# A change to a kernel

A Trainium2 kernel in raw Bass. Each change is traced through the code before it is run; then its result is given, and at the end why.

## The reference

~~~python
import numpy as np
import jax
import jax.numpy as jnp
def _softmax(x, axis=-1):
    return jax.nn.softmax(x, axis=axis)
def _gelu(x):
    return jax.nn.gelu(x, approximate=True)
def _silu(x):
    return jax.nn.silu(x)
def _sigmoid(x):
    return jax.nn.sigmoid(x)
def _layernorm(x, axis=-1, eps=1e-5):
    m = jnp.mean(x, axis=axis, keepdims=True)
    v = jnp.var(x, axis=axis, keepdims=True)
    return (x - m) / jnp.sqrt(v + eps)
def _scatter_add(tgt, idx, src, axis=0):
    return tgt.at[idx].add(src)
def _segment_sum(src, seg, n):
    return jax.ops.segment_sum(src, seg, n)
kernel_name = 'mk_adj_preln_d1_adj_512_4799a3'
def setup_inputs(seed: int = 0):
    np.random.seed(seed)
    _w = jnp.asarray
    def _rec_inputs():
        import jax
        import jax.numpy as jnp
        _gk = jax.random.key(seed)
        x = -0.0002928 + 1 * jax.random.normal(jax.random.fold_in(_gk, 1), (8192, 512), jnp.float32)
        _a = jax.random.bernoulli(jax.random.fold_in(_gk, 2), 0.000488281, (8192, 8192))
        _a = jnp.logical_or(_a, jnp.swapaxes(_a, -1, -2))
        _a = jnp.logical_or(_a, jnp.eye(8192, dtype=bool))
        _af = _a.astype(jnp.float32)
        _af = _af * jax.random.uniform(jax.random.fold_in(_gk, 3), (8192, 8192), jnp.float32, 0.05, 5.41998)
        adj = _af
        return x, adj
    x, adj = _rec_inputs()
    def _L0_gnn_setup():
        import jax, jax.numpy as jnp
        import numpy as np
        N = 8192
        D = 512
        EPS = 1e-12
        key = jax.random.key(seed)
        k1, k2 = jax.random.split(key)
        cur = jax.random.normal(k1, (N, D), dtype=jnp.float32)
        incidence_m = jax.random.normal(k2, (N, N), dtype=jnp.float32)
        return {'cur': cur, 'incidence_m': incidence_m}
    _L0_gnn_all = _L0_gnn_setup()
    _L0_gnn_in = {k: v for k, v in _L0_gnn_all.items() if k in ()}
    del _L0_gnn_all
    return {
        "x": x,
        "adj": adj,
    }
def reference(x, adj):
    import jax
    import jax.numpy as jnp
    def _L0_gnn_ref(cur, incidence_m):
        import jax, jax.numpy as jnp
        import numpy as np
        N = 8192
        D = 512
        EPS = 1e-12
        mask = incidence_m > 0
        head = jax.lax.stop_gradient(mask.astype(incidence_m.dtype))
        head = head / jnp.maximum(jnp.sqrt(jnp.sum(head * head, axis=-1, keepdims=True)), EPS)
        inc = incidence_m + head
        edge_fea = inc @ cur
        edge_degree = jnp.sum(inc, axis=-1, keepdims=True)
        return edge_fea / edge_degree
    h = jnp.maximum(_layernorm(x, axis=-1), 0.0)
    x = x + _L0_gnn_ref(h, adj)
    return x
_drawn_inputs = setup_inputs
def setup_inputs(seed=0):
    import zlib
    import numpy as np
    out = dict(_drawn_inputs(seed))
    spreads = {}
    factors = {}
    for name, (base, spread) in spreads.items():
        noise = np.random.default_rng([zlib.crc32(name.encode()), seed]).standard_normal(out[name].shape)
        drawn = base * np.exp(spread * noise) if base else spread * noise
        out[name] = jnp.asarray(drawn.astype(out[name].dtype))
    for name, factor in factors.items():
        out[name] = (out[name] * factor).astype(out[name].dtype)
    return out
~~~

## The kernel

This version passes the check below. Parts that the changes do not touch are left out, as marked.

~~~python
import concourse.bass as bass
from concourse import mybir
from contextlib import ExitStack
P = 128
def add_graph_layer(nc, x, adj, out):
    fp32 = mybir.dt.float32
    bf16 = mybir.dt.bfloat16
    u32 = mybir.dt.uint32
    u16 = mybir.dt.uint16
    ALU = mybir.AluOpType
    ACT = mybir.ActivationFunctionType
    AX = mybir.AxisListType
    N, D = x.shape
    TILES = N // P
    EPS_NORM = 1e-5
    EPS_HEAD = 1e-12
    SEGS = 8
    SEG = N // SEGS
    CAND = 8 * SEGS
    QUARTERS = 4
    QCOLS = N // QUARTERS
    SEGS_Q = SEGS // QUARTERS
    SLOTS = 24
    BIAS = 128
    TOP = BIAS + N - 1
    OWN = 11
    SPILL = SLOTS - OWN
    FAR = 1000.0
    GROUPS = [(0, 6), (6, OWN)]
    ROWS = 4
    LN = N // (P * ROWS)
    KB = N // P
    HCH = 8
    NCH = KB // HCH
# ... lines 35 to 38 left out
    ctx = ExitStack()
    with ctx:
        def sb(name, shape, dt):
            return ctx.enter_context(nc.sbuf_tensor(name, shape, dt))
        def sem(name):
            return ctx.enter_context(nc.semaphore(name))
        h = nc.dram_tensor("h_scratch", [N, D], fp32, kind="Internal").ap()
        h_ln = h.rearrange("(c p j) d -> c p j d", p=P, j=ROWS)
        h_blk = h.rearrange("(c k p) d -> c p k d", p=P, k=HCH)
        A = sb("adj_tile", [P, 2, N], fp32)
        G = sb("gathered", [P, 2, OWN + 1, D], fp32)
        diag = sb("diag", [P, 2, OWN, P], fp32)
        ident = sb("ident", [P, P], fp32)
# ... lines 52 to 60 left out
        srt = sb("sorted_keys", [P, 2, SLOTS], u32)
        idx = sb("slot_column", [P, 2, SLOTS], u32)
# ... lines 63 to 65 left out
        incn = sb("slot_inc_normed", [P, 2, SLOTS], fp32)
        cnt = sb("count", [P, 2], fp32)
# ... lines 68 to 78 left out
        late_all = sb("late_spill", [P, TILES], fp32)
        negf = sb("negative_flags", [P, QUARTERS * TILES], fp32)
        negs = sb("negative_quarters", [P, TILES], fp32)
        over = sb("overfull", [P, TILES], fp32)
        slotno = sb("slot_number", [P, SPILL], fp32)
        spillno = sb("spill_number", [P, SPILL], fp32)
        lane = sb("lane_number", [P, P], fp32)
        tri = sb("lanes_before", [P, P], fp32)
        spilln = sb("spill_count", [P, 2], fp32)
        miss = sb("spill_miss", [P, SPILL], fp32)
        place = sb("spill_place", [P, SPILL], fp32)
        onehot = sb("spill_onehot", [P, SPILL, P], fp32)
        pay = sb("spill_payload", [P, SPILL, 3], fp32)
        spidx = sb("spill_column", [P, 2], u32)
        W = sb("spill_matrix", [P, 2, P], fp32)
        tnum = sb("tile_number", [1, TILES], fp32)
        badm = sb("bad_rows", [P, TILES], fp32)
# ... lines 96 to 115 left out
        acc = [ctx.enter_context(nc.psum_tensor(f"acc{b}", [P, D], fp32)) for b in range(2)]
        poff = ctx.enter_context(nc.psum_tensor("poff", [P, 512], fp32))
        pspill = ctx.enter_context(nc.psum_tensor("pspill", [P, 512], fp32))
        ptr = [ctx.enter_context(nc.psum_tensor(f"ptr{b}", [P, 512], fp32)) for b in range(2)]
        pdense = ctx.enter_context(nc.psum_tensor("pdense", [P, D], fp32))
# ... lines 121 to 136 left out
        count_ready = sem("count_ready")
# ... lines 138 to 140 left out
        sort = sem("sort")
        unpacked = sem("unpacked")
        spill_counted = sem("spill_counted")
        spill_offset = sem("spill_offset")
        place_step = sem("place_step")
        place_ready = sem("place_ready")
        pay_ready = sem("pay_ready")
        onehot_ready = sem("onehot_ready")
        spill_moved = sem("spill_moved")
        spidx_ready = sem("spidx_ready")
        w_ready = sem("w_ready")
        bad_marked = sem("bad_marked")
# ... lines 153 to 157 left out
        gathered = [[sem(f"gathered{b}{g}") for g in range(len(GROUPS) + 1)] for b in range(2)]
        acc_ready = sem("acc_ready")
# ... lines 160 to 175 left out
        def hold(eng, signal, value):
            eng.wait_ge(signal, value)
            eng.sem_inc(passed, 1)
        RANKED = 1
        ROUNDS = SLOTS // 8
        top = [[2 + 4 * r + half for half in range(2)] for r in range(ROUNDS)]
        drop = [[4 + 4 * r + half for half in range(2)] for r in range(ROUNDS - 1)]
        SORT = top[-1][1]
        def sorted_(i, b, n):
            return i * (2 * SORT) + (b * SORT + n)
        block = ctx.enter_context(nc.Block())
        LAST = TILES // 2 - 1
        @block.sync
        def _(sp):
            def ln_load(i, b):
                sp.dma_start(xin[:, b], x_ln[i * 4 + b]).then_inc(ln_loaded[b], 16)
            def ln_store(i, b):
                sp.wait_ge(ln_done, i * 4 + b + 1)
                sp.dma_start(h_ln[i * 4 + b], hst[:, b % 2]).then_inc(h_stored[b], 16)
            def load_tile(i, b):
                for q in range(QUARTERS):
                    hold(sp, idx_found, i * (2 * SEGS) + (b - 2) * SEGS + (q + 1) * SEGS_Q)
                    sp.wait_ge(negs_checked, i * (2 * QUARTERS) + (b - 2) * QUARTERS + q + 1)
                    sp.dma_start(A[:, b, q * QCOLS:(q + 1) * QCOLS],
                                 adj_t[i * 2 + b, :, q * QCOLS:(q + 1) * QCOLS]).then_inc(adj_loaded[b][q], 16)
            def load_x(i, b):
                sp.dma_start(xres[:, b], x_t[i * 2 + b]).then_inc(x_loaded[b], 16)
            def store_tile(i, b):
                hold(sp, out_ready, i * 2 + b + 1)
                sp.dma_start(out_t[i * 2 + b], osb[:, b]).then_inc(out_stored[b], 16)
            for b in range(4):
                ln_load(0, b)
            def ln_chunks(first, end):
                with sp.Fori(first, end) as i:
                    for b in range(4):
                        ln_store(i - 1, b)
                        ln_load(i, b)
            def load_quarter(b, q):
                sp.dma_start(A[:, b, q * QCOLS:(q + 1) * QCOLS],
                             adj_t[b, :, q * QCOLS:(q + 1) * QCOLS]).then_inc(adj_loaded[b][q], 16)
# ... lines 216 to 258 left out
        def _(pool):
            steps = [0]
            def step(ins):
                steps[0] += 1
                ins.then_inc(const_step, 1)
                pool.wait_ge(const_step, steps[0])
            step(nc.gpsimd.memset(ident[:], 0.0))
            step(nc.gpsimd.affine_select(out=ident[:], in_=ident[:], compare_op=ALU.not_equal, fill=1.0,
# ... lines 267 to 273 left out
            step(nc.gpsimd.iota(slotno[:], pattern=[[1, SPILL]], base=OWN, channel_multiplier=0,
                                allow_small_or_imprecise_dtypes=True))
            step(nc.gpsimd.iota(spillno[:], pattern=[[1, SPILL]], base=0, channel_multiplier=0,
                                allow_small_or_imprecise_dtypes=True))
            step(nc.gpsimd.iota(lane[:], pattern=[[1, P]], base=0, channel_multiplier=0,
                                allow_small_or_imprecise_dtypes=True))
            step(nc.gpsimd.iota(pay[:, :, 1], pattern=[[0, SPILL]], base=0, channel_multiplier=1,
                                allow_small_or_imprecise_dtypes=True))
# ... lines 282 to 284 left out
            pool.sem_inc(consts_set, 1)
            nc.gpsimd.memset(G[:, 0], 0.0).then_inc(zeroed, 1)
            nc.gpsimd.memset(G[:, 1], 0.0).then_inc(zeroed, 1)
            pool.wait_ge(zeroed, 2)
            for b in range(4):
                pool.wait_ge(h_stored[b], 16 * (LN // 4))
            def gather(b, s, column, done):
                nc.gpsimd.indirect_dma_start(
                    out=G[:, b, s, :], out_offset=None, in_=h[:, :],
                    in_offset=bass.IndirectOffsetOnAxis(ap=column, axis=0),
                    bounds_check=N - 1, oob_is_err=False).then_inc(done, 16)
            def gather_tile(i, b, first=False):
                if not first:
                    pool.wait_ge(acc_ready, i * 2 + b - 1)
                hold(pool, unpacked, i * 6 + b * 3 + 3)
                for s in range(OWN):
                    if s == 3:
                        hold(pool, place_ready, i * 4 + b * 2 + 2)
                        for k in range(SPILL):
                            last = nc.gpsimd.tensor_scalar(onehot[:, k], lane[:], place[:, k:k + 1], None,
                                                           ALU.is_equal)
                        last.then_inc(onehot_ready, 1)
                    gather(b, s, idx[:, b, s:s + 1], gathered[b][0 if s < GROUPS[0][1] else 1])
                hold(pool, spidx_ready, i * 2 + b + 1)
                gather(b, OWN, spidx[:, b:b + 1], gathered[b][2])
# ... lines 310 to 315 left out
        def _(act):
            def ln_sqrt(i, b):
                act.wait_ge(ln_var, i * 4 + b + 1)
                nc.scalar.activation(sd[:, b % 2], ve[:, b % 2], ACT.Sqrt).then_inc(ln_root, 1)
            def ln_apply(i, b, first=False):
                act.wait_ge(ln_scaled, i * 4 + b + 1)
                if not first or b >= 2:
                    act.wait_ge(h_stored[(b + 2) % 4], i * 16 + 16 * (b >= 2))
                for j in range(ROWS):
                    last = nc.scalar.activation(hst[:, b % 2, j], xin[:, b, j], ACT.Relu,
                                                bias=nb[:, b % 2, j:j + 1], scale=rs[:, b % 2, j:j + 1])
                last.then_inc(ln_done, 1)
# ... lines 328 to 331 left out
            def check(i, b, q, first=False):
                if not first:
                    act.wait_ge(negs_checked, i * (2 * QUARTERS) + b * QUARTERS + q - 1)
                act.wait_ge(adj_loaded[b][q], i * 16 + 16)
                nc.scalar.activation(junk[:, q % 2], A[:, b, q * QCOLS:(q + 1) * QCOLS], ACT.Relu, scale=-1.0,
                                     accum_out=neg_all[:, bass.ds(i * (2 * QUARTERS) + (b * QUARTERS + q), 1)]
                                     ).then_inc(negs_checked, 1)
            def keys16(b, half):
                return keys[:, b, half].bitcast(u16).rearrange("p (c h) -> p c h", h=2)
            cv16 = [cv[:, b].bitcast(u16).rearrange("p (c h) -> p c h", h=2) for b in range(2)]
            def heads(i, b, first=False):
                act.wait_ge(vals_found, i * (2 * SEGS) + (b + 1) * SEGS)
                if not first:
                    act.wait_ge(full_ready, i * 4 + b * 2 - 2)
                nc.scalar.activation(sign[:, b], cv[:, b], ACT.Sign,
                                     accum_out=cnt[:, b:b + 1]).then_inc(count_ready, 1)
                for half in range(2):
                    nc.scalar.activation(keys16(b, half)[:, :, 0], cv16[b][:, :, 1 - half],
                                         ACT.Copy).then_inc(halves_ready, 1)
                act.wait_ge(count_ready, i * 2 + b + 1)
                nc.scalar.activation(spilln[:, b:b + 1], cnt[:, b:b + 1], ACT.Relu,
                                     bias=minus_own[:]).then_inc(spill_counted, 1)
                nc.scalar.activation(root[:, b:b + 1], cnt[:, b:b + 1], ACT.Sqrt).then_inc(root_ready, 1)
                nc.scalar.activation(signf[:, b], cv[:, b, 7::8], ACT.Sign,
                                     accum_out=full_all[:, bass.ds(i * 2 + b, 1)]).then_inc(full_ready, 1)
                nc.scalar.activation(cnt_all[:, bass.ds(i * 2 + b, 1)], cnt[:, b:b + 1],
                                     ACT.Copy).then_inc(full_ready, 1)
            def unpack(i, b):
                act.wait_ge(sort, sorted_(i, b, SORT))
                v16 = val[:, b].bitcast(u16).rearrange("p (s h) -> p s h", h=2)
                s16 = [srt[:, half].bitcast(u16).rearrange("p (s h) -> p s h", h=2) for half in range(2)]
                nc.scalar.activation(idx[:, b], s16[0][:, :, 1], ACT.Copy, bias=float(TOP),
                                     scale=-1.0).then_inc(unpacked, 1)
                nc.scalar.activation(v16[:, :, 1], s16[0][:, :, 0], ACT.Copy).then_inc(unpacked, 1)
                nc.scalar.activation(v16[:, :, 0], s16[1][:, :, 0], ACT.Copy).then_inc(unpacked, 1)
                act.wait_ge(unpacked, i * 6 + b * 3 + 3)
                nc.scalar.activation(pay[:, :, 0], idx[:, b, OWN:], ACT.Copy).then_inc(pay_ready, 1)
            def diag_tile(i, b, first=False):
                act.wait_ge(inc_ready, i * 2 + b + 1)
                nc.scalar.activation(pay[:, :, 2], incn[:, b, OWN:], ACT.Copy).then_inc(pay_ready, 1)
                if not first:
                    act.wait_ge(acc_ready, i * 2 + b - 1)
                for lo, hi in GROUPS:
                    for s in range(lo, hi):
                        last = nc.scalar.activation(diag[:, b, s], ident[:], ACT.Copy, scale=incn[:, b, s:s + 1])
                    last.then_inc(diag_ready, 1)
            def spill_columns(i, b):
                act.wait_ge(spill_moved, i * 2 + b + 1)
                nc.scalar.activation(spidx[:, b:b + 1], pspill[:, 0:1], ACT.Copy).then_inc(spidx_ready, 1)
            def finish_tile(i, b):
                act.wait_ge(acc_ready, i * 2 + b + 1)
                nc.scalar.activation(osb[:, b], acc[b][:], ACT.Copy).then_inc(out_ready, 1)
            def period(t, t1, t2, first=False):
                if t:
                    for q in range(QUARTERS):
                        check(*t, q, first=False)
                if t2:
                    spill_columns(*t2)
                if t:
                    heads(*t, first=first)
                if t1:
                    unpack(*t1)
                    diag_tile(*t1, first=not t2 or t2 is True)
                if t2:
                    finish_tile(*t2)
            with act.Fori(1, LN // 8) as i:
# ... lines 398 to 407 left out
            period((0, 1), (0, 0), None, first=True)
# ... lines 409 to 414 left out
            spill_columns(LAST, 1)
            finish_tile(LAST, 1)
            act.wait_ge(list_ready, 1)
            n = act.value_load(badnu[0:1, 0:1], min_val=0, max_val=TILES)
            with act.If(n > 0):
                with act.Fori(0, n) as j:
                    act.wait_ge(d_count, j + 1)
                    nc.scalar.activation(drt[:], dcnt[:], ACT.Sqrt).then_inc(d_root, 1)
        @block.vector
        def _(dve):
            LNS = ROWS + ROWS + 1
# ... lines 426 to 447 left out
            def find_values(i, b, g):
                if g % SEGS_Q == 0:
                    hold(dve, adj_loaded[b][g // SEGS_Q], i * 16 + 16)
                nc.vector.max(out=cv[:, b, 8 * g:8 * g + 8],
                              in_=A[:, b, g * SEG:(g + 1) * SEG]).then_inc(vals_found, 1)
            def find_places(i, b, g):
                hold(dve, vals_found, i * (2 * SEGS) + b * SEGS + g + 1)
                nc.vector.max_index(out=ci[:, b, 8 * g:8 * g + 8], in_max=cv[:, b, 8 * g:8 * g + 8],
                                    in_values=A[:, b, g * SEG:(g + 1) * SEG]).then_inc(idx_found, 1)
            def rank_all(i, b):
                dve.wait_ge(idx_found, i * (2 * SEGS) + (b + 1) * SEGS)
                nc.vector.scalar_tensor_tensor(
                    out=rank0[:].rearrange("p (s e) -> p s e", e=8),
                    in0=ci[:, b].rearrange("p (s e) -> p s e", e=8),
                    scalar=-1.0, in1=segtab[:].unsqueeze(2).broadcast_to([P, SEGS, 8]),
                    op0=ALU.mult, op1=ALU.add).then_inc(rank_step, 1)
            def rank_keys(i, b):
                dve.wait_ge(rank_step, i * 2 + b + 1)
                dve.wait_ge(halves_ready, i * 4 + b * 2 + 2)
                k16 = keys[:, b].bitcast(u16).rearrange("p l (c h) -> p l c h", h=2)
                nc.vector.scalar_tensor_tensor(
                    out=k16[:, :, :, 1], in0=cv[:, b].unsqueeze(1).broadcast_to([P, 2, CAND]), scalar=0.0,
                    in1=rank0[:].unsqueeze(1).broadcast_to([P, 2, CAND]),
                    op0=ALU.is_gt, op1=ALU.mult).then_inc(sort, 1)
            def take_top(i, b, r):
                for half in range(2):
                    hold(dve, sort, sorted_(i, b, drop[r - 1][half] if r else RANKED))
                    nc.vector.max(out=srt[:, half, 8 * r:8 * r + 8].bitcast(fp32),
                                  in_=keys[:, b, half].bitcast(fp32)).then_inc(sort, 1)
            def drop_top(i, b, r):
                for half in range(2):
                    k = keys[:, b, half].bitcast(fp32)
                    hold(dve, sort, sorted_(i, b, top[r][half]))
                    nc.vector.match_replace(out=k, in_to_replace=srt[:, half, 8 * r:8 * r + 8].bitcast(fp32),
                                            in_values=k, imm_value=0.0).then_inc(sort, 1)
            WEIGH = 5
            def weigh_1(i, b):
                dve.wait_ge(unpacked, i * 6 + b * 3 + 3)
                nc.vector.tensor_scalar(pos[:], val[:, b].bitcast(fp32), 0.0, None, ALU.is_gt).then_inc(weigh, 1)
                dve.wait_ge(root_ready, i * 2 + b + 1)
                nc.vector.tensor_scalar(rootc[:], root[:, b:b + 1], EPS_HEAD, None, ALU.max).then_inc(weigh, 1)
            def weigh_2(i, b):
                dve.wait_ge(weigh, i * (2 * WEIGH) + (b * WEIGH + 2))
                nc.vector.reciprocal(head[:], rootc[:]).then_inc(weigh, 1)
            def weigh_3(i, b):
                dve.wait_ge(weigh, i * (2 * WEIGH) + (b * WEIGH + 3))
                nc.vector.scalar_tensor_tensor(out=inc[:], in0=pos[:], scalar=head[:], in1=val[:, b].bitcast(fp32),
                                               op0=ALU.mult, op1=ALU.add, accum_out=deg[:]).then_inc(weigh, 1)
            def weigh_4(i, b):
                dve.wait_ge(weigh, i * (2 * WEIGH) + (b * WEIGH + 4))
                nc.vector.reciprocal(rdeg[:], deg[:]).then_inc(weigh, 1)
            def weigh_5(i, b):
                dve.wait_ge(weigh, i * (2 * WEIGH) + (b * WEIGH + 5))
                nc.vector.tensor_scalar(incn[:, b], inc[:], rdeg[:], None, ALU.mult).then_inc(inc_ready, 1)
            def place_1(i, b):
                dve.wait_ge(count_ready, i * 2 + b + 1)
                nc.vector.tensor_scalar(miss[:], slotno[:], cnt[:, b:b + 1], FAR,
                                        ALU.is_ge, ALU.mult).then_inc(place_step, 1)
            def place_2(i, b):
                dve.wait_ge(spill_offset, i * 2 + b + 1)
                nc.vector.tensor_scalar(late_all[:, bass.ds(i * 2 + b, 1)], spilln[:, b:b + 1], poff[:, 0:1],
                                        float(P) + 0.5, ALU.add, ALU.is_gt).then_inc(place_ready, 1)
                dve.wait_ge(place_step, i * 2 + b + 1)
                nc.vector.scalar_tensor_tensor(out=place[:], in0=spillno[:], scalar=poff[:, 0:1], in1=miss[:],
                                               op0=ALU.add, op1=ALU.add).then_inc(place_ready, 1)
            def spill_matrix(i, b):
                dve.wait_ge(spidx_ready, i * 2 + b + 1)
                nc.vector.tensor_scalar(W[:, b], lane[:], pspill[:, 1:2], pspill[:, 2:3],
                                        ALU.is_equal, ALU.mult).then_inc(w_ready, 1)
            def period(t, t1, t2):
                for g in range(SEGS):
                    if t:
                        find_values(*t, g)
                    if t1:
                        if g == 0:
                            rank_all(*t1)
                        if g == 1:
                            rank_keys(*t1)
                            place_1(*t1)
                        if g >= 2 and g < 7 and g % 2 == 0:
                            take_top(*t1, (g - 2) // 2)
                        if g >= 2 and g < 6 and g % 2 == 1:
                            drop_top(*t1, (g - 2) // 2)
                    if t2 and g == 7:
                        spill_matrix(*t2)
                for g in range(SEGS):
                    if t:
                        find_places(*t, g)
                    if t1:
                        if g == 0:
                            weigh_1(*t1)
                            place_2(*t1)
                        if g == 1:
                            weigh_2(*t1)
                        if g == 2:
                            weigh_3(*t1)
                        if g == 3:
                            weigh_4(*t1)
                        if g == 4:
                            weigh_5(*t1)
# ... lines 548 to 558 left out
            period((0, 1), (0, 0), None)
            with dve.Fori(1, TILES // 2) as i:
                period((i, 0), (i - 1, 1), (i - 1, 0))
                period((i, 1), (i, 0), (i - 1, 1))
            period(None, (LAST, 1), (LAST, 0))
            spill_matrix(LAST, 1)
            steps = [0]
            def step(ins):
                steps[0] += 1
                ins.then_inc(list_step, 1)
                dve.wait_ge(list_step, steps[0])
            dve.wait_ge(negs_checked, TILES * QUARTERS)
            step(nc.vector.tensor_scalar(negf[:], neg_all[:], 0.0, None, ALU.not_equal))
            step(nc.vector.tensor_reduce(negs[:], negf[:].rearrange("p (t q) -> p t q", q=QUARTERS),
# ... lines 573 to 579 left out
            dve.wait_ge(place_ready, TILES * 2)
            nc.vector.tensor_tensor(badm[:], over[:], late_all[:], ALU.add).then_inc(bad_marked, 1)
# ... lines 582 to 586 left out
            for r in range(TILES // 8):
                e = slice(8 * r, 8 * r + 8)
                step(nc.vector.max(out=badl[:, e], in_=badk[:]))
                step(nc.vector.match_replace(out=badk[:], in_to_replace=badl[:, e], in_values=badk[:],
                                             imm_value=0.0))
            nc.vector.tensor_scalar(badu[:], badl[:], -1.0, 0.0, ALU.add, ALU.max).then_inc(list_ready, 1)
            dve.wait_ge(list_ready, 1)
            n = dve.value_load(badnu[0:1, 0:1], min_val=0, max_val=TILES)
            D_STEPS = 3
            with dve.If(n > 0):
                with dve.Fori(0, n) as j:
# ... lines 598 to 617 left out
                    nc.vector.scalar_tensor_tensor(out=osb[:, 0], in0=pdense[:], scalar=drd[:], in1=xres[:, 0],
                                                   op0=ALU.mult, op1=ALU.add).then_inc(d_out, 1)
        @block.tensor
        def _(pe):
            pe.wait_ge(consts_set, 1)
            def offsets(i, b):
                pe.wait_ge(spill_counted, i * 2 + b + 1)
                nc.tensor.matmul(poff[:, 0:1], tri[:], spilln[:, b:b + 1], start=True, stop=True).then_inc(spill_offset, 1)
            def move_spill(i, b):
                pe.wait_ge(pay_ready, i * 4 + b * 2 + 2)
                pe.wait_ge(onehot_ready, i * 2 + b + 1)
                for k in range(SPILL):
                    last = nc.tensor.matmul(pspill[:, 0:3], onehot[:, k], pay[:, k], start=(k == 0),
                                            stop=(k == SPILL - 1))
                last.then_inc(spill_moved, 1)
            def product(i, b, first=False):
                if not first:
                    pe.wait_ge(out_ready, i * 2 + b - 1)
                pe.wait_ge(x_loaded[b], i * 16 + 16)
                nc.tensor.matmul(acc[b][:], ident[:], xres[:, b], start=True, stop=False)
                for g, (lo, hi) in enumerate(GROUPS):
                    pe.wait_ge(diag_ready, i * (2 * len(GROUPS)) + b * len(GROUPS) + g + 1)
                    pe.wait_ge(gathered[b][g], i * (16 * (hi - lo)) + 16 * (hi - lo))
                    for s in range(lo, hi):
                        nc.tensor.matmul(acc[b][:], diag[:, b, s], G[:, b, s], start=False, stop=False)
                pe.wait_ge(w_ready, i * 2 + b + 1)
                pe.wait_ge(gathered[b][len(GROUPS)], i * 16 + 16)
                nc.tensor.matmul(acc[b][:], W[:, b], G[:, b, OWN], start=False, stop=True).then_inc(acc_ready, 1)
            offsets(0, 0)
            move_spill(0, 0)
            for b in range(2):
                offsets((b + 1) // 2, (b + 1) % 2)
                product(0, b, first=True)
                move_spill((b + 1) // 2, (b + 1) % 2)
            with pe.Fori(1, LAST) as i:
                for b in range(2):
                    i1, b1 = (i, 1) if b == 0 else (i + 1, 0)
                    offsets(i1, b1)
                    product(i, b)
                    move_spill(i1, b1)
            offsets(LAST, 1)
            product(LAST, 0)
            move_spill(LAST, 1)
            product(LAST, 1)
            pe.wait_ge(bad_marked, 1)
            nc.tensor.matmul(poff[0:1, 0:TILES], ones[:], badm[:], start=True, stop=True).then_inc(bad_summed, 1)
            pe.wait_ge(list_ready, 1)
            n = pe.value_load(badnu[0:1, 0:1], min_val=0, max_val=TILES)
            with pe.If(n > 0):
                with pe.Fori(0, n) as j:
                    pe.wait_ge(d_inc, j + 1)
                    for k in range(KB + 1):
                        if k < KB:
# ... lines 671 to 681 left out
_INS = ['x', 'adj']
_OUTS = [((8192, 512), 'float32')]
def kernel(**inputs):
# ... lines 685 to 690 left out
    for name in _INS:
        a = _np.ascontiguousarray(inputs[name])
        arrays[f"in_{name}_dram"] = a
        args.append(nc.dram_tensor(f"in_{name}_dram", a.shape, _mybir.dt.from_np(a.dtype), kind="ExternalInput").ap())
    for i, (shape, dtype) in enumerate(_OUTS):
        dt = _mybir.dt.from_np(_np.dtype(dtype))
        args.append(nc.dram_tensor(f"out_{i}_dram", shape, dt, kind="ExternalOutput").ap())
# ... lines 698 to 702 left out
~~~

## The check

Each version is built for the chip and then run in the instruction-level simulator with its race detector on. The run must end, and the outputs must be finite and agree with the reference within bounds. A version can fail by a data race, a semaphore race, a deadlock, NaN or inf, wrong values, a read of memory that it has not written, or a refusal by the build. The simulator fills memory that was never written with NaN and refuses most reads of bytes that still belong to an earlier tile.

## Change 1, to the kernel above

~~~diff
--- before.py
+++ after.py
@@ -23,10 +23,12 @@
     SLOTS = 24
     BIAS = 128
     TOP = BIAS + N - 1
-    OWN = 11
+    OWN = 6
     SPILL = SLOTS - OWN
-    FAR = 1000.0
-    GROUPS = [(0, 6), (6, OWN)]
+    EXTRA = 4
+    PLACES = EXTRA * P
+    PAY = 2 * SPILL + 1
+    GROUPS = [(0, 3), (3, OWN)]
     ROWS = 4
     LN = N // (P * ROWS)
     KB = N // P
@@ -46,7 +48,7 @@
         h_ln = h.rearrange("(c p j) d -> c p j d", p=P, j=ROWS)
         h_blk = h.rearrange("(c k p) d -> c p k d", p=P, k=HCH)
         A = sb("adj_tile", [P, 2, N], fp32)
-        G = sb("gathered", [P, 2, OWN + 1, D], fp32)
+        G = sb("gathered", [P, 2, OWN + EXTRA, D], fp32)
         diag = sb("diag", [P, 2, OWN, P], fp32)
         ident = sb("ident", [P, P], fp32)
         ones = sb("ones", [P, 1], fp32)
@@ -76,21 +78,26 @@
         neg_all = sb("negatives", [P, QUARTERS * TILES], fp32)
         full_all = sb("full_segments", [P, TILES], fp32)
         cnt_all = sb("counts", [P, TILES], fp32)
-        late_all = sb("late_spill", [P, TILES], fp32)
+        end_all = sb("spill_end", [P, TILES], fp32)
         negf = sb("negative_flags", [P, QUARTERS * TILES], fp32)
         negs = sb("negative_quarters", [P, TILES], fp32)
         over = sb("overfull", [P, TILES], fp32)
-        slotno = sb("slot_number", [P, SPILL], fp32)
-        spillno = sb("spill_number", [P, SPILL], fp32)
-        lane = sb("lane_number", [P, P], fp32)
         tri = sb("lanes_before", [P, P], fp32)
+        differ = sb("difference", [P, P], bf16)
+        placeno = sb("place_number", [P, PLACES], fp32)
+        first_of = sb("place_minus_slot", [P, EXTRA, SPILL], fp32)
         spilln = sb("spill_count", [P, 2], fp32)
-        miss = sb("spill_miss", [P, SPILL], fp32)
-        place = sb("spill_place", [P, SPILL], fp32)
-        onehot = sb("spill_onehot", [P, SPILL, P], fp32)
-        pay = sb("spill_payload", [P, SPILL, 3], fp32)
-        spidx = sb("spill_column", [P, 2], u32)
-        W = sb("spill_matrix", [P, 2, P], fp32)
+        pay = sb("spill_payload", [P, 2, PAY], fp32)
+        reach = sb("from_first_place", [P, PLACES], bf16)
+        owner = sb("owner", [P, PLACES], fp32)
+        brought = sb("brought", [P, EXTRA, PAY], fp32)
+        hit = sb("own_entry", [P, EXTRA, SPILL], fp32)
+        taken = sb("taken", [P, EXTRA, 2, SPILL], fp32)
+        sum9 = sb("sum_of_9", [P, EXTRA, 2, SPILL // 2], fp32)
+        sum3 = sb("sum_of_3", [P, EXTRA, 2, SPILL // 6], fp32)
+        entry = sb("entry", [P, EXTRA, 2], fp32)
+        spidx = sb("spill_column", [P, 2, EXTRA], u32)
+        W = sb("spill_matrix", [P, 2, EXTRA, P], fp32)
         tnum = sb("tile_number", [1, TILES], fp32)
         badm = sb("bad_rows", [P, TILES], fp32)
         badk = sb("bad_key", [1, TILES], fp32)
@@ -115,9 +122,11 @@
         drd = sb("dense_inv_degree", [P, 1], fp32)
         acc = [ctx.enter_context(nc.psum_tensor(f"acc{b}", [P, D], fp32)) for b in range(2)]
         poff = ctx.enter_context(nc.psum_tensor("poff", [P, 512], fp32))
-        pspill = ctx.enter_context(nc.psum_tensor("pspill", [P, 512], fp32))
+        powner = ctx.enter_context(nc.psum_tensor("powner", [P, PLACES], fp32))
+        pbrought = ctx.enter_context(nc.psum_tensor("pbrought", [P, 512], fp32))
+        pturned = ctx.enter_context(nc.psum_tensor("pturned", [P, PLACES], fp32))
         ptr = [ctx.enter_context(nc.psum_tensor(f"ptr{b}", [P, 512], fp32)) for b in range(2)]
-        pdense = ctx.enter_context(nc.psum_tensor("pdense", [P, D], fp32))
+        pdense = powner
         const_step = sem("const_step")
         passed = sem("passed")
         consts_set = sem("consts_set")
@@ -142,11 +151,14 @@
         unpacked = sem("unpacked")
         spill_counted = sem("spill_counted")
         spill_offset = sem("spill_offset")
-        place_step = sem("place_step")
-        place_ready = sem("place_ready")
+        offset_ready = sem("offset_ready")
         pay_ready = sem("pay_ready")
-        onehot_ready = sem("onehot_ready")
-        spill_moved = sem("spill_moved")
+        reach_ready = sem("reach_ready")
+        owner_found = sem("owner_found")
+        owner_ready = sem("owner_ready")
+        spill_brought = sem("spill_brought")
+        brought_ready = sem("brought_ready")
+        pick = sem("pick")
         spidx_ready = sem("spidx_ready")
         w_ready = sem("w_ready")
         bad_marked = sem("bad_marked")
@@ -271,14 +283,15 @@
             for s in range(SEGS):
                 step(nc.gpsimd.memset(segtab[:, s:s + 1], float(TOP - SEG * s)))
             step(nc.gpsimd.memset(minus_own[:], -float(OWN)))
-            step(nc.gpsimd.iota(slotno[:], pattern=[[1, SPILL]], base=OWN, channel_multiplier=0,
+            step(nc.gpsimd.iota(placeno[:], pattern=[[1, PLACES]], base=0, channel_multiplier=0,
                                 allow_small_or_imprecise_dtypes=True))
-            step(nc.gpsimd.iota(spillno[:], pattern=[[1, SPILL]], base=0, channel_multiplier=0,
+            step(nc.gpsimd.iota(first_of[:], pattern=[[P, EXTRA], [-1, SPILL]], base=0, channel_multiplier=1,
                                 allow_small_or_imprecise_dtypes=True))
-            step(nc.gpsimd.iota(lane[:], pattern=[[1, P]], base=0, channel_multiplier=0,
-                                allow_small_or_imprecise_dtypes=True))
-            step(nc.gpsimd.iota(pay[:, :, 1], pattern=[[0, SPILL]], base=0, channel_multiplier=1,
-                                allow_small_or_imprecise_dtypes=True))
+            step(nc.gpsimd.memset(differ[:], 0.0))
+            step(nc.gpsimd.affine_select(out=differ[:], in_=differ[:], compare_op=ALU.not_equal, fill=1.0,
+                                         base=0, pattern=[[-1, P]], channel_multiplier=1))
+            step(nc.gpsimd.affine_select(out=differ[:], in_=differ[:], compare_op=ALU.not_equal, fill=-1.0,
+                                         base=-1, pattern=[[-1, P]], channel_multiplier=1))
             step(nc.gpsimd.memset(tri[:], 1.0))
             step(nc.gpsimd.affine_select(out=tri[:], in_=tri[:], compare_op=ALU.is_gt, fill=0.0,
                                          base=0, pattern=[[1, P]], channel_multiplier=-1))
@@ -293,20 +306,43 @@
                     out=G[:, b, s, :], out_offset=None, in_=h[:, :],
                     in_offset=bass.IndirectOffsetOnAxis(ap=column, axis=0),
                     bounds_check=N - 1, oob_is_err=False).then_inc(done, 16)
+            PICK = 8
             def gather_tile(i, b, first=False):
+                hold(pool, offset_ready, i * 4 + b * 2 + 2)
+                if not first or b:
+                    hold(pool, owner_found, i * 2 + b)
+                nc.gpsimd.tensor_scalar(reach[:], placeno[:], pay[:, b, PAY - 1:PAY], None,
+                                        ALU.is_ge).then_inc(reach_ready, 1)
                 if not first:
-                    pool.wait_ge(acc_ready, i * 2 + b - 1)
+                    hold(pool, acc_ready, i * 2 + b - 1)
                 hold(pool, unpacked, i * 6 + b * 3 + 3)
                 for s in range(OWN):
-                    if s == 3:
-                        hold(pool, place_ready, i * 4 + b * 2 + 2)
-                        for k in range(SPILL):
-                            last = nc.gpsimd.tensor_scalar(onehot[:, k], lane[:], place[:, k:k + 1], None,
-                                                           ALU.is_equal)
-                        last.then_inc(onehot_ready, 1)
                     gather(b, s, idx[:, b, s:s + 1], gathered[b][0 if s < GROUPS[0][1] else 1])
+                n = [0]
+                def next_step(ins):
+                    n[0] += 1
+                    ins.then_inc(pick, 1)
+                    hold(pool, pick, i * (2 * PICK) + (b * PICK + n[0]))
+                hold(pool, brought_ready, i * 2 + b + 1)
+                next_step(nc.gpsimd.tensor_tensor(
+                    hit[:], brought[:, :, PAY - 1:PAY].broadcast_to([P, EXTRA, SPILL]), first_of[:], ALU.subtract))
+                next_step(nc.gpsimd.tensor_scalar(hit[:], hit[:], 0.0, None, ALU.is_equal))
+                next_step(nc.gpsimd.tensor_tensor(
+                    taken[:], brought[:, :, 0:2 * SPILL].rearrange("p g (c k) -> p g c k", c=2),
+                    hit[:].unsqueeze(2).broadcast_to([P, EXTRA, 2, SPILL]), ALU.mult))
+                next_step(nc.gpsimd.tensor_tensor(sum9[:], taken[:, :, :, 0:SPILL // 2],
+                                                  taken[:, :, :, SPILL // 2:], ALU.add))
+                third = SPILL // 6
+                next_step(nc.gpsimd.tensor_tensor(sum3[:], sum9[:, :, :, 0:third], sum9[:, :, :, third:2 * third],
+                                                  ALU.add))
+                next_step(nc.gpsimd.tensor_tensor(sum3[:], sum3[:], sum9[:, :, :, 2 * third:], ALU.add))
+                next_step(nc.gpsimd.tensor_tensor(entry[:].unsqueeze(3), sum3[:, :, :, 0:1], sum3[:, :, :, 1:2], ALU.add))
+                next_step(nc.gpsimd.tensor_tensor(entry[:].unsqueeze(3), entry[:].unsqueeze(3), sum3[:, :, :, 2:3], ALU.add))
+                nc.gpsimd.tensor_scalar(spidx[:, b], entry[:, :, 0], -1.0, float(TOP), ALU.mult,
+                                        ALU.add).then_inc(spidx_ready, 1)
                 hold(pool, spidx_ready, i * 2 + b + 1)
-                gather(b, OWN, spidx[:, b:b + 1], gathered[b][2])
+                for g in range(EXTRA):
+                    gather(b, OWN + g, spidx[:, b, g:g + 1], gathered[b][2])
             for b in range(2):
                 gather_tile(0, b, first=True)
             with pool.Fori(1, TILES // 2) as i:
@@ -360,40 +396,58 @@
                 act.wait_ge(sort, sorted_(i, b, SORT))
                 v16 = val[:, b].bitcast(u16).rearrange("p (s h) -> p s h", h=2)
                 s16 = [srt[:, half].bitcast(u16).rearrange("p (s h) -> p s h", h=2) for half in range(2)]
+                nc.scalar.activation(pay[:, b, 0:SPILL], s16[0][:, OWN:, 1], ACT.Copy).then_inc(pay_ready, 1)
                 nc.scalar.activation(idx[:, b], s16[0][:, :, 1], ACT.Copy, bias=float(TOP),
                                      scale=-1.0).then_inc(unpacked, 1)
                 nc.scalar.activation(v16[:, :, 1], s16[0][:, :, 0], ACT.Copy).then_inc(unpacked, 1)
                 nc.scalar.activation(v16[:, :, 0], s16[1][:, :, 0], ACT.Copy).then_inc(unpacked, 1)
-                act.wait_ge(unpacked, i * 6 + b * 3 + 3)
-                nc.scalar.activation(pay[:, :, 0], idx[:, b, OWN:], ACT.Copy).then_inc(pay_ready, 1)
-            def diag_tile(i, b, first=False):
+            def first_places(i, b):
+                act.wait_ge(spill_offset, i * 2 + b + 1)
+                nc.scalar.activation(pay[:, b, PAY - 1:PAY], poff[:, 0:1], ACT.Copy).then_inc(offset_ready, 1)
+                nc.scalar.activation(end_all[:, bass.ds(i * 2 + b, 1)], poff[:, 0:1], ACT.Identity,
+                                     bias=spilln[:, b:b + 1]).then_inc(offset_ready, 1)
+            def copy_owner(i, b):
+                act.wait_ge(owner_found, i * 2 + b + 1)
+                nc.scalar.activation(owner[:], powner[:], ACT.Copy).then_inc(owner_ready, 1)
+            def diag_tile(i, b):
                 act.wait_ge(inc_ready, i * 2 + b + 1)
-                nc.scalar.activation(pay[:, :, 2], incn[:, b, OWN:], ACT.Copy).then_inc(pay_ready, 1)
-                if not first:
-                    act.wait_ge(acc_ready, i * 2 + b - 1)
+                nc.scalar.activation(pay[:, b, SPILL:2 * SPILL], incn[:, b, OWN:], ACT.Copy).then_inc(pay_ready, 1)
                 for lo, hi in GROUPS:
                     for s in range(lo, hi):
                         last = nc.scalar.activation(diag[:, b, s], ident[:], ACT.Copy, scale=incn[:, b, s:s + 1])
                     last.then_inc(diag_ready, 1)
-            def spill_columns(i, b):
-                act.wait_ge(spill_moved, i * 2 + b + 1)
-                nc.scalar.activation(spidx[:, b:b + 1], pspill[:, 0:1], ACT.Copy).then_inc(spidx_ready, 1)
+            def copy_brought(i, b):
+                act.wait_ge(spill_brought, i * 2 + b + 1)
+                nc.scalar.activation(brought[:], pbrought[:, 0:EXTRA * PAY].rearrange("p (g c) -> p g c", g=EXTRA),
+                                     ACT.Copy).then_inc(brought_ready, 1)
+            def spill_matrix(i, b):
+                act.wait_ge(spidx_ready, i * 2 + b + 1)
+                for g in range(EXTRA):
+                    last = nc.scalar.activation(W[:, b, g], pturned[:, g * P:(g + 1) * P], ACT.Copy,
+                                                scale=entry[:, g, 1:2])
+                last.then_inc(w_ready, 1)
             def finish_tile(i, b):
                 act.wait_ge(acc_ready, i * 2 + b + 1)
                 nc.scalar.activation(osb[:, b], acc[b][:], ACT.Copy).then_inc(out_ready, 1)
             def period(t, t1, t2, first=False):
-                if t:
-                    for q in range(QUARTERS):
-                        check(*t, q, first=False)
-                if t2:
-                    spill_columns(*t2)
+                for q in range(QUARTERS):
+                    if t:
+                        check(*t, q)
+                    if t2 and q == 0:
+                        spill_matrix(*t2)
+                if t1:
+                    copy_owner(*t1)
                 if t:
                     heads(*t, first=first)
                 if t1:
                     unpack(*t1)
-                    diag_tile(*t1, first=not t2 or t2 is True)
+                if t:
+                    first_places(*t)
                 if t2:
                     finish_tile(*t2)
+                if t1:
+                    diag_tile(*t1)
+                    copy_brought(*t1)
             with act.Fori(1, LN // 8) as i:
                 for b in range(4):
                     ln_sqrt(i, b)
@@ -405,6 +459,7 @@
                     q = (c - LN // 2) // 2
                     check(0, 0, q, first=q < 2)
             heads(0, 0, first=True)
+            first_places(0, 0)
             period((0, 1), (0, 0), None, first=True)
             period((1, 0), (0, 1), (0, 0))
             period((1, 1), (1, 0), (0, 1))
@@ -412,7 +467,7 @@
                 period((i, 0), (i - 1, 1), (i - 1, 0))
                 period((i, 1), (i, 0), (i - 1, 1))
             period(None, (LAST, 1), (LAST, 0))
-            spill_columns(LAST, 1)
+            spill_matrix(LAST, 1)
             finish_tile(LAST, 1)
             act.wait_ge(list_ready, 1)
             n = act.value_load(badnu[0:1, 0:1], min_val=0, max_val=TILES)
@@ -499,22 +554,7 @@
             def weigh_5(i, b):
                 dve.wait_ge(weigh, i * (2 * WEIGH) + (b * WEIGH + 5))
                 nc.vector.tensor_scalar(incn[:, b], inc[:], rdeg[:], None, ALU.mult).then_inc(inc_ready, 1)
-            def place_1(i, b):
-                dve.wait_ge(count_ready, i * 2 + b + 1)
-                nc.vector.tensor_scalar(miss[:], slotno[:], cnt[:, b:b + 1], FAR,
-                                        ALU.is_ge, ALU.mult).then_inc(place_step, 1)
-            def place_2(i, b):
-                dve.wait_ge(spill_offset, i * 2 + b + 1)
-                nc.vector.tensor_scalar(late_all[:, bass.ds(i * 2 + b, 1)], spilln[:, b:b + 1], poff[:, 0:1],
-                                        float(P) + 0.5, ALU.add, ALU.is_gt).then_inc(place_ready, 1)
-                dve.wait_ge(place_step, i * 2 + b + 1)
-                nc.vector.scalar_tensor_tensor(out=place[:], in0=spillno[:], scalar=poff[:, 0:1], in1=miss[:],
-                                               op0=ALU.add, op1=ALU.add).then_inc(place_ready, 1)
-            def spill_matrix(i, b):
-                dve.wait_ge(spidx_ready, i * 2 + b + 1)
-                nc.vector.tensor_scalar(W[:, b], lane[:], pspill[:, 1:2], pspill[:, 2:3],
-                                        ALU.is_equal, ALU.mult).then_inc(w_ready, 1)
-            def period(t, t1, t2):
+            def period(t, t1):
                 for g in range(SEGS):
                     if t:
                         find_values(*t, g)
@@ -523,20 +563,16 @@
                             rank_all(*t1)
                         if g == 1:
                             rank_keys(*t1)
-                            place_1(*t1)
                         if g >= 2 and g < 7 and g % 2 == 0:
                             take_top(*t1, (g - 2) // 2)
                         if g >= 2 and g < 6 and g % 2 == 1:
                             drop_top(*t1, (g - 2) // 2)
-                    if t2 and g == 7:
-                        spill_matrix(*t2)
                 for g in range(SEGS):
                     if t:
                         find_places(*t, g)
                     if t1:
                         if g == 0:
                             weigh_1(*t1)
-                            place_2(*t1)
                         if g == 1:
                             weigh_2(*t1)
                         if g == 2:
@@ -556,12 +592,11 @@
                 if c > LN // 2:
                     find_places(0, 0, c - LN // 2 - 1)
             find_places(0, 0, SEGS - 1)
-            period((0, 1), (0, 0), None)
+            period((0, 1), (0, 0))
             with dve.Fori(1, TILES // 2) as i:
-                period((i, 0), (i - 1, 1), (i - 1, 0))
-                period((i, 1), (i, 0), (i - 1, 1))
-            period(None, (LAST, 1), (LAST, 0))
-            spill_matrix(LAST, 1)
+                period((i, 0), (i - 1, 1))
+                period((i, 1), (i, 0))
+            period(None, (LAST, 1))
             steps = [0]
             def step(ins):
                 steps[0] += 1
@@ -577,8 +612,9 @@
             step(nc.vector.tensor_tensor(over[:], over[:], negs[:], ALU.add))
             step(nc.vector.scalar_tensor_tensor(out=over[:], in0=cnt_all[:], scalar=0.5, in1=over[:],
                                                 op0=ALU.is_lt, op1=ALU.add))
-            dve.wait_ge(place_ready, TILES * 2)
-            nc.vector.tensor_tensor(badm[:], over[:], late_all[:], ALU.add).then_inc(bad_marked, 1)
+            dve.wait_ge(offset_ready, TILES * 2)
+            nc.vector.scalar_tensor_tensor(out=badm[:], in0=end_all[:], scalar=float(PLACES), in1=over[:],
+                                           op0=ALU.is_gt, op1=ALU.add).then_inc(bad_marked, 1)
             dve.wait_ge(bad_summed, 1)
             step(nc.vector.tensor_scalar(badk[:], poff[0:1, 0:TILES], 0.0, 0.0, ALU.is_gt, ALU.add,
                                          accum_out=badn[:]))
@@ -623,13 +659,19 @@
             def offsets(i, b):
                 pe.wait_ge(spill_counted, i * 2 + b + 1)
                 nc.tensor.matmul(poff[:, 0:1], tri[:], spilln[:, b:b + 1], start=True, stop=True).then_inc(spill_offset, 1)
-            def move_spill(i, b):
+            def find_owner(i, b, first=False):
+                if not first:
+                    pe.wait_ge(owner_ready, i * 2 + b)
+                pe.wait_ge(reach_ready, i * 2 + b + 1)
+                nc.tensor.matmul(powner[:], differ[:], reach[:], start=True, stop=True).then_inc(owner_found, 1)
+            def bring_spill(i, b):
+                pe.wait_ge(owner_ready, i * 2 + b + 1)
                 pe.wait_ge(pay_ready, i * 4 + b * 2 + 2)
-                pe.wait_ge(onehot_ready, i * 2 + b + 1)
-                for k in range(SPILL):
-                    last = nc.tensor.matmul(pspill[:, 0:3], onehot[:, k], pay[:, k], start=(k == 0),
-                                            stop=(k == SPILL - 1))
-                last.then_inc(spill_moved, 1)
+                for g in range(EXTRA):
+                    of_group = owner[:, g * P:(g + 1) * P]
+                    nc.tensor.matmul(pbrought[:, g * PAY:(g + 1) * PAY], of_group, pay[:, b], start=True, stop=True)
+                    last = nc.tensor.matmul(pturned[:, g * P:(g + 1) * P], of_group, ident[:], start=True, stop=True)
+                last.then_inc(spill_brought, 1)
             def product(i, b, first=False):
                 if not first:
                     pe.wait_ge(out_ready, i * 2 + b - 1)
@@ -641,23 +683,32 @@
                     for s in range(lo, hi):
                         nc.tensor.matmul(acc[b][:], diag[:, b, s], G[:, b, s], start=False, stop=False)
                 pe.wait_ge(w_ready, i * 2 + b + 1)
-                pe.wait_ge(gathered[b][len(GROUPS)], i * 16 + 16)
-                nc.tensor.matmul(acc[b][:], W[:, b], G[:, b, OWN], start=False, stop=True).then_inc(acc_ready, 1)
+                pe.wait_ge(gathered[b][len(GROUPS)], i * (16 * EXTRA) + 16 * EXTRA)
+                for g in range(EXTRA):
+                    last = nc.tensor.matmul(acc[b][:], W[:, b, g], G[:, b, OWN + g], start=False,
+                                            stop=(g == EXTRA - 1))
+                last.then_inc(acc_ready, 1)
+            def period(t, t1, t2, **first):
+                find_owner(*t1, **first)
+                if t2:
+                    product(*t2, **first)
+                if t:
+                    offsets(*t)
+                bring_spill(*t1)
             offsets(0, 0)
-            move_spill(0, 0)
-            for b in range(2):
-                offsets((b + 1) // 2, (b + 1) % 2)
-                product(0, b, first=True)
-                move_spill((b + 1) // 2, (b + 1) % 2)
-            with pe.Fori(1, LAST) as i:
-                for b in range(2):
-                    i1, b1 = (i, 1) if b == 0 else (i + 1, 0)
-                    offsets(i1, b1)
-                    product(i, b)
-                    move_spill(i1, b1)
-            offsets(LAST, 1)
-            product(LAST, 0)
-            move_spill(LAST, 1)
+            period((0, 1), (0, 0), None, first=True)
+            find_owner(0, 1)
+            product(0, 0, first=True)
+            offsets(1, 0)
+            bring_spill(0, 1)
+            find_owner(1, 0)
+            product(0, 1, first=True)
+            offsets(1, 1)
+            bring_spill(1, 0)
+            with pe.Fori(2, TILES // 2) as i:
+                period((i, 0), (i - 1, 1), (i - 1, 0))
+                period((i, 1), (i, 0), (i - 1, 1))
+            period(None, (LAST, 1), (LAST, 0))
             product(LAST, 1)
             pe.wait_ge(bad_marked, 1)
             nc.tensor.matmul(poff[0:1, 0:TILES], ones[:], badm[:], start=True, stop=True).then_inc(bad_summed, 1)
~~~

### Trace

1. Hunks in order.
- Constants: OWN 11→6, so SPILL is 18; EXTRA 4, PLACES 512, PAY 37; GROUPS (0,3),(3,6).
- SBUF: G has 10 slots; `onehot`, `place`, `miss` and `lane` go; `differ`, `placeno`, `first_of`, `reach`, `owner`, `brought`, `hit`, `taken`, `sum9`, `sum3`, `entry` arrive; `spidx` and `W` gain EXTRA; `pay` gains a b index.
- PSUM: `pspill` goes; `powner`, `pbrought` and `pturned` come; `pdense = powner`.
- Semaphores: offset_ready, reach_ready, owner_found, owner_ready, spill_brought, brought_ready and pick are new.
- GpSimd: new constants, `reach`, an eight-step selection, four extra gathers.
- ScalarE: `first_places`, `copy_owner`, `copy_brought` and `spill_matrix`, with a new period order.
- VectorE: `place_1`, `place_2` and `spill_matrix` go; `badm` uses `end_all`.
- TensorE: `find_owner`, `bring_spill`, four W products, new period order.

2. Space. G falls from 49152 to 40960 bytes per partition, diag from 11264 to 6144, and onehot's 6656 go. W's growth of 3072, `placeno` 2048, `owner` 2048, `reach` 1024 and a few KiB of small tiles do not exceed that. PSUM: acc×2, poff, powner, pbrought, pturned, ptr×2 make eight banks of 2 KiB, exactly what the Trainium skill (PSUM) gives. `pbrought` uses 4·37=148 columns, and `powner` 512 columns is one full bank.

3. Mathematics. `tri` keeps 1 for p<c, so `poff` is an exclusive prefix sum. `differ` has 1 at p=c and -1 at p=c+1, so row m of `powner` is reach[m]−reach[m+1]: 1 exactly where offset[m] ≤ place < offset[m+1]; lane 127 owns the rest. 0, 1 and −1 are exact in bf16. `of_group` as stationary gives pbrought[place] = pay[owner], and with `ident` pturned[place, lane].
`hit` compares the offset with g·128+p−k, hence k = place−offset. Summing 18→9→3→1 picks one entry. `spidx` = TOP − code matches `idx`. An empty place has code 0, column 8319, out of bounds and skipped, with weight 0 on G that was zeroed or holds finite rows. W[place, lane] times G[place] adds to the lane. Correct.

4. Could PLACES overflow give wrong values? Mean degree is about 9 per row, so the mean spill is about 404 per tile with a deviation near 30. A tile above 512 has `end_all` > 512 in its last spilling lane, which marks `badm` and sends it to the dense path, whose lines are partly left out. The limit is exact: end 512 uses places 0..511.

5. Counters, tile n=2i+b. next_step is called 8 times and PICK=8; `hold(pool, pick, i*(2*PICK)+(b*PICK+n[0]))` for i=1, b=0, first step waits 17, after 16 from two tiles. offset_ready has 2 per tile: waits 2n+2, end 128. pay_ready has 2 per tile (unpack, diag_tile). gathered[b][2] has 64 per tile, waited `i*(16*EXTRA)+16*EXTRA`; groups 3·16=48 each. owner_found for reach of n waits n, i.e. tile n−1. All agree. Each DMA wait is for the whole total, and the next gathers on that semaphore follow acc_ready of n−2, so no partial fill passes.

6. Deadlock? ScalarE period n runs check(n), spill_matrix(n−2), copy_owner(n−1), heads(n), unpack(n−1), first_places(n), finish(n−2), diag(n−1), copy_brought(n−1). TensorE period n runs find_owner(n−1), product(n−2), offsets(n), bring(n−1).
spill_matrix(n−2) needs spidx(n−2), from brought(n−2), the end of ScalarE period n−1. copy_owner(n−1) needs reach(n−1), from first_places(n−1) one period earlier and GpSimd done with n−2. heads(n) needs VectorE's values(n), interleaved with rank(n−1), which needs halves from heads(n−1). first_places(n) needs offsets(n) behind product(n−2): diag(n−2) was made last period, w(n−2) this period, gathers follow spidx(n−2). diag(n−1) needs weigh(n−1), which needs unpacked(n−1), already issued. copy_brought(n−1) needs pay_ready and owner_ready, both earlier.
GpSimd tile n needs reach before unpacked(n); copy_owner(n) is released by that reach. No cycle.
First trips: offsets(0,0); find_owner(0,0) skips owner_ready; the two hand-written periods match n=2 and 3; the loop from i=2 continues; tail (LAST,1),(LAST,0) then product(LAST,1). The sync engine's loop is left out; the store of n−2 now comes ahead of diag(n−1) in the ScalarE period, and its new prerequisites there, copy_owner(n−1) and first_places(n), are the ones traced above.

7. Single buffers, next writer against last reader.
- `poff`: offsets(n) follows find_owner(n−1), which waits reach_ready, which follows both offset_ready of n−1.
- `reach`: owner_found of n−1. `powner`: owner_ready of n−1.
- `owner`: copy_owner(n) follows copy_brought(n−1), which waited spill_brought(n−1).
- `pbrought`/`pturned`: bring(n) follows product(n−1), which waits w_ready(n−1); spidx_ready(n−1) before it followed brought_ready.
- `brought`: copy_brought(n) follows spill_matrix(n−1), which waited spidx_ready(n−1); the selection steps are each held.
- `entry`: GpSimd's n waits brought_ready(n), behind bring(n), behind w_ready(n−1).
Is w_ready on only the last of four activations enough? The Trainium skill (PSUM) calls the ScalarE queue strict FIFO, so the earlier three precede it.

8. Double buffers and removed waits. diag_tile loses its acc_ready wait: diag[b] of n was read by product(n−2), and finish(n−2), waiting acc_ready, stands in ScalarE period n, before diag(n) in period n+1. W[b] likewise. G[b], spidx[b]: `hold(pool, acc_ready, i*2+b-1)`. pay[b] offset column: first_places(n) follows spill_matrix(n−2), whose spidx_ready lies behind bring(n−2). spilln[b]: heads(n) follows copy_owner(n−1), behind reach(n−1), whose offset_ready count 2n includes n−2. idx[b]: unpack(n) follows finish(n−2).

9. `srt` is one buffer, and unpack adds a read without `unpacked`: `pay[:, b, 0:SPILL]` from `s16[0]`. Could take_top of the next tile overwrite it? VectorE's weigh_1 waits three `unpacked` increments, all from activations queued after the pay copy on the FIFO engine, before the next take_top. Closed.

10. Legality. GpSimd touches only SBUF (`brought`, `owner` are copies out of PSUM). `find_owner` is bf16 by bf16, the others fp32 by fp32, all into fp32 PSUM. Free dimensions of `taken` number three. `badm`'s operands have equal [P,64] shapes, and `end_all` is written for every tile, (0,0) by the call before the first period. GpSimd steps reading a preceding output are held.

11. Weighing. No step leaves a fault. The riskiest new accesses are the single `entry` and `pturned` shared across tiles, closed by `pe.wait_ge(w_ready, i * 2 + b + 1)` ahead of `bring_spill`. Residual doubt lies in the left-out sync and dense lines. Forecast: it passes.

Verdict before the run: it passes the check (chance of passing: 82 in 100).

### Result

The version passed the check.

## Why change 1 passed

A near version failed with a data race:

~~~text
RaceCondition: Single-core race (core 0)
WRITE(sorted_keys) without proper synchronization with prior op READ(sorted_keys) which is Activation instruction #109, but this WRITE is only synchronized with Activation instructions through #108.
Prior Instruction I-967 : ACT Activation out=[dt.float32@spill_payload_set:[[74, 128], [1, 18]]] in=[dt.uint16@sorted_keys_set+13:[[96, 128], [2, 18]], 0, 1, 0] func=ActivationFunctionType.Copy  update:S[pay_ready]++1
Current Instruction I-1897 : DVE Max out=[dt.float32@sorted_keys_set:[[48, 128], [1, 8]]] in=[dt.float32@keys_set+128:[[256, 128], [1, 64]]]  update:S[sort]++1
~~~

From that version to this one:

~~~diff
--- before.py
+++ after.py
@@ -397,9 +397,9 @@
                 v16 = val[:, b].bitcast(u16).rearrange("p (s h) -> p s h", h=2)
                 s16 = [srt[:, half].bitcast(u16).rearrange("p (s h) -> p s h", h=2) for half in range(2)]
+                nc.scalar.activation(pay[:, b, 0:SPILL], s16[0][:, OWN:, 1], ACT.Copy).then_inc(pay_ready, 1)
                 nc.scalar.activation(idx[:, b], s16[0][:, :, 1], ACT.Copy, bias=float(TOP),
                                      scale=-1.0).then_inc(unpacked, 1)
                 nc.scalar.activation(v16[:, :, 1], s16[0][:, :, 0], ACT.Copy).then_inc(unpacked, 1)
                 nc.scalar.activation(v16[:, :, 0], s16[1][:, :, 0], ACT.Copy).then_inc(unpacked, 1)
-                nc.scalar.activation(pay[:, b, 0:SPILL], s16[0][:, OWN:, 1], ACT.Copy).then_inc(pay_ready, 1)
             def first_places(i, b):
                 act.wait_ge(spill_offset, i * 2 + b + 1)
~~~

The point that the near version tests is `srt`, declared `[P, 2, SLOTS]`. The 2 is the key half, so every tile writes the same bytes. `unpack` now has a ScalarE read of it that signals only `pay_ready`, which VectorE never waits on. VectorE's `take_top` for the next tile writes `srt`. Its only cover is `weigh_1` of the tile before, which waits `unpacked, i * 6 + b * 3 + 3`.

Here the `pay[:, b, 0:SPILL]` copy comes before the three activations that increment `unpacked`. The third increment therefore implies that the copy is done, ScalarE being strict FIFO (the Trainium skill, PSUM).

In the near version the same copy came after them. The message shows this: READ by I-967, offset 13 in u16 (2·6+1, column OWN, high half), Activation #109, while the VectorE Max I-1897 was synchronized only through #108, the last `unpacked` increment.

The rule is that a wait on a compute instruction's increment covers that instruction and the compute instructions before it on that engine. The code gives the wait, the message the limit. In the earlier kernel the payload copy read `idx`, not `srt`, so the question did not arise.

The trace in hindsight. The forecast was right. Step 9 decided it: it named the shared `srt`, the read that does not increment `unpacked` and the `unpacked` wait in `weigh_1`, which is the pair in the near version's message. No conclusion is false here, but step 6 gives the ScalarE order loosely: `spill_matrix` stands after `check` of quarter 0 and before the other three quarters, which makes no cycle. The recount agrees: G 49152 to 40960 bytes, eight PSUM banks, a first pick wait of 17 at i=1, mean spill near 404. Steps 7 and 9 rest on ScalarE's FIFO order; the run agrees with it. Doubts over the left-out sync and dense lines are settled for the simulator only; which tiles took the dense path is not shown, and a chip was not run.

To carry over. When a change adds a compute instruction's read of a buffer shared by successive tiles, check that it carries the increment that the next writer's engine waits on, or is issued before the compute instruction of the same engine that carries it, not merely near it.
